# A change to a kernel

A Trainium2 kernel in raw Bass. Each change is traced through the code before it is run; then its result is given, and at the end why.

## The inputs

From the reference program:

~~~python
kernel_name = 'mk_gnn_preln_d1_gnn_r8_0f360e'
_drawn_inputs = setup_inputs
def setup_inputs(seed: int=0):
    np.random.seed(seed)
    _w = jnp.asarray
    def _rec_inputs():
        import jax
        import jax.numpy as jnp
        _gk = jax.random.key(seed)
        x = -0.0009044 + 1 * jax.random.normal(jax.random.fold_in(_gk, 1), (12500, 16), jnp.float32)
        src = jax.random.randint(jax.random.fold_in(_gk, 2), (400000,), 0, 12500, jnp.int32)
        dst = jnp.minimum((12500 * jax.random.uniform(jax.random.fold_in(_gk, 3), (400000,)) ** 2.0).astype(jnp.int32), 99999)
        _o = jnp.argsort(dst, stable=True)
        src = src[_o]
        dst = dst[_o]
        edge_attr_64 = -2.32664e-05 + 0.999985 * jax.random.normal(jax.random.fold_in(_gk, 12), (400000, 64), jnp.float32)
        edge_weight1 = jax.random.uniform(jax.random.fold_in(_gk, 13), (400000, 1), jnp.float32, 0.0, 1)
        return (x, src, dst, edge_attr_64, edge_weight1)
    x, src, dst, edge_attr_64, edge_weight1 = _rec_inputs()
    def _L0_gnn_setup():
        import jax, jax.numpy as jnp
        import numpy as np
        N_NODES = 12500
        N_EDGES = 800000
        H = 16
        RF_DIM = 64
        key = jax.random.key(seed)
        ks = jax.random.split(key, 7)
        feat = jax.random.normal(ks[0], (N_NODES, H), dtype=jnp.float32)
        review_feat = jax.random.normal(ks[1], (N_EDGES, RF_DIM), dtype=jnp.float32)
        edge_w = jax.random.uniform(ks[2], (N_EDGES, 1), dtype=jnp.float32)
        src_idx = jax.random.randint(ks[3], (N_EDGES,), 0, N_NODES, dtype=jnp.int32)
        dst_idx = jax.random.randint(ks[4], (N_EDGES,), 0, N_NODES, dtype=jnp.int32)
        b1 = float(np.sqrt(6.0 / (H + H)))
        W_node = jax.random.uniform(ks[5], (H, H), minval=-b1, maxval=b1, dtype=jnp.float32)
        b2 = float(np.sqrt(6.0 / (H + RF_DIM)))
        W_review = jax.random.uniform(ks[6], (H, RF_DIM), minval=-b2, maxval=b2, dtype=jnp.float32)
        return {'feat': feat, 'review_feat': review_feat, 'edge_w': edge_w, 'src_idx': src_idx, 'dst_idx': dst_idx, 'W_node': W_node, 'W_review': W_review}
    _L0_gnn_all = _L0_gnn_setup()
    _L0_gnn_in = {k: v for k, v in _L0_gnn_all.items() if k in ('W_node', 'W_review')}
    del _L0_gnn_all
    return {'x': x, 'src': src, 'dst': dst, 'edge_attr_64': edge_attr_64, 'edge_weight1': edge_weight1, 'L0_gnn_W_node': _L0_gnn_in['W_node'], 'L0_gnn_W_review': _L0_gnn_in['W_review']}
def setup_inputs(seed=0):
    import zlib
    import numpy as np
    out = dict(_drawn_inputs(seed))
    spreads = {}
    factors = {}
    for name, (base, spread) in spreads.items():
        noise = np.random.default_rng([zlib.crc32(name.encode()), seed]).standard_normal(out[name].shape)
        drawn = base * np.exp(spread * noise) if base else spread * noise
        out[name] = jnp.asarray(drawn.astype(out[name].dtype))
    for name, factor in factors.items():
        out[name] = (out[name] * factor).astype(out[name].dtype)
    return out
~~~

## The kernel

This version passes the check below. Parts that the changes do not touch are left out, as marked.

~~~python
from contextlib import ExitStack
import concourse.bass as bass
from concourse import mybir
ALU = mybir.AluOpType
ACT = mybir.ActivationFunctionType
AX = mybir.AxisListType
F32 = mybir.dt.float32
I32 = mybir.dt.int32
F16 = mybir.dt.float16
U8 = mybir.dt.uint8
P = 128
J = 5
GROUP = J * P
WINDOW = 64
EPS = 1e-5
BANK = 512
LISTS = 125
CHUNK = 25 * P
GATHERED = 8
SORTED = 17
GROUPS = LISTS // J
CHUNKS = 98
NA = 4
LOW = NA * P
STEPS = 16
RANKS = P // STEPS
WIDTH = (4, 6, 7, 7, 7, 8, 8, 8, 8, 8, 8, 8, 7, 7, 6, 5)
BACK = (12.0, 10.0, 12.0, 13.0, 12.0, 14.5, 15.0, 15.5, 16.25, 17.5, 17.0, 16.5, 15.0, 16.0, 14.0, 13.0)
WIDEST = 8
BITS = 3
HALF = WIDEST // 2
UPPERS = [sum(w > HALF for w in WIDTH[:x]) for x in range(STEPS + 1)]
SHIFT = 2 * NA
ROUNDS_SRC = 12
ZERO = 64
def start_of(j):
    x = j // RANKS
    return int(min(max((49 * (2 * j + 1)) / 128 - BACK[x], 0) // 1, CHUNKS - NA * WIDTH[x]))
START = [start_of(j) for j in range(P)]
BLOCKS = STEPS // 2
COLS = 2 * RANKS
HOT = COLS * LISTS + 4
SCALE = 8192.0
ROUNDER = float(3 << 22)
RS = 5
RP = 6
FIRST = 4
FIRST0 = 8
PER_STEPS = STEPS - FIRST
SUMS = [[]] + [list(range(25 * (x - 1) // 15, 25 * x // 15)) for x in range(1, STEPS)]
PER_PHASE = PER_STEPS + GROUPS
PER_FIRST = STEPS - FIRST0
assert PER_STEPS % RP == 0
def slot_of(x):
    return (x - FIRST) % RP
def slot_no(q):
    return slot_of(FIRST0 + q)
def first_in(slot):
    return [q for q in range(RP) if slot_no(q) == slot][0]
def step_of(g):
    return [y for y in range(STEPS) if g in SUMS[y]][0]
def place_p(x):
    return x - FIRST + sum(len(SUMS[y]) for y in range(x))
def place_s(g, last):
    return (0 if last else max(0, step_of(g) - FIRST + 1)) + g
def bass_gnn_preln(
    nc: bass.Bass,
    x: bass.AP,
# ... lines 69 to 75 left out
):
    N, H = x.shape
    E, R = edge_attr.shape
    F = R + H
    FS = R + 2 * H
    C = LISTS
    NP = N // C
    TILES = E // P
    NG = TILES // J
    NQ = GATHERED * GROUPS
    NSG = SORTED * GROUPS
    QT = GATHERED * LISTS
    NPAD = CHUNKS * P
    assert E == C * CHUNK and TILES == (GATHERED + SORTED) * LISTS and N == C * NP
    assert N <= NPAD <= N + WINDOW and NQ == (SORTED - 1) * PER_STEPS + PER_FIRST
    h_ext = nc.dram_tensor("h_ext", (2 * NPAD, H), F32, kind="Internal").ap()
    low_dram = nc.dram_tensor("low_dram", (1, SORTED * P * LISTS + 4), F16, kind="Internal").ap()
    base_dram = nc.dram_tensor("base_dram", (2, NG), F32, kind="Internal").ap()
    BLOCK = 32
    QB = NPAD // (4 * BLOCK)
    ROUNDS = 7
    RB = QB // ROUNDS
    LAST = (N - 3 * QB * BLOCK) // BLOCK
    REST_ROWS = N - (3 * QB + LAST) * BLOCK
    assert QB == ROUNDS * RB and 0 < REST_ROWS and QB - RB < LAST < QB
    def by_blocks(dram, sbuf, low, high):
        for q in range(4):
            end = high if q < 3 else min(high, LAST)
            first = q * QB
            yield (dram[(first + low) * BLOCK:(first + end) * BLOCK, :].rearrange("(k p) f -> p k f", p=BLOCK),
                   sbuf[q * BLOCK:(q + 1) * BLOCK, low:end, :])
        if high == QB:
            yield (dram[N - REST_ROWS:N, :], sbuf[3 * BLOCK:3 * BLOCK + REST_ROWS, LAST, :])
    with ExitStack() as ctx:
        def sb(name, shape, dt=F32):
            return ctx.enter_context(nc.sbuf_tensor(name, shape, dt))
        def sem(name):
            return ctx.enter_context(nc.semaphore(name))
# ... lines 114 to 116 left out
        rel_t = sb("rel_t", [P, TILES])
# ... lines 118 to 148 left out
        vals_s = mid[:, 0:RS * J * FS].rearrange("p (s j f) -> p s j f", s=RS, f=FS)
        sel_s = mid[:, RS * J * FS:RS * J * (FS + WINDOW)].rearrange("p (s j w) -> p s j w", s=RS, w=WINDOW)
# ... lines 151 to 156 left out
        vals_p = sb("vals_p", [P, RP, J, F])
        sel_p = sb("sel_p", [P, RP, J, WINDOW])
        hit_p = sb("hit_p", [P, RP, J, WINDOW], F16)
# ... lines 160 to 169 left out
        rel_p = sb("rel_p", [P, RP, J, 2], F16)
# ... lines 171 to 189 left out
        found = [ctx.enter_context(nc.psum_tensor(f"found{i}", [P, 2 * BANK], F32)) for i in range(2)]
        seg = [ctx.enter_context(nc.psum_tensor(f"seg{i}", [P, BANK], F32)) for i in range(2)]
        edge_h = [ctx.enter_context(nc.psum_tensor(f"edge_h{i}", [P, BANK], F32)) for i in range(2)]
        HP = J * 2 * H
# ... lines 194 to 229 left out
        NEXT = 20
# ... lines 231 to 248 left out
        h_in = [sem(f"h_in{s}") for s in range(RP)]
        rel_s_in = sem("rel_s_in")
        rel_p_in = sem("rel_p_in")
        hit_s_in = sem("hit_s_in")
        hit_p_in = sem("hit_p_in")
        sel_s_in = sem("sel_s_in")
        sel_p_in = sem("sel_p_in")
        summed_s = sem("summed_s")
        summed_p = sem("summed_p")
        acc_step = sem("acc_step")
# ... lines 259 to 267 left out
        PARTS = 4
# ... lines 269 to 271 left out
        FIRST_WGT = len(idx_parts)
        FIRST_W = FIRST_WGT + len(tile_parts)
        FIRST_POS = FIRST_W + 1
        FIRST_LOW = FIRST_POS + len(rank_parts)
        FIRST_REL = FIRST_LOW + len(rank_parts)
        TURNS = FIRST_REL + len(tile_parts)
        TURNED = 4
        PART_F = H // TURNED
        def groups_unsorted(x):
            return SUMS[x + 1] if x + 1 < STEPS else []
        def seg_p(x):
            return seg[x % 2][0:F, 0:WINDOW]
        def seg_s(g):
            x = step_of(g)
            n = 1 + g - SUMS[x][0]
            return seg[x % 2][0:FS, n * WINDOW:(n + 1) * WINDOW]
        def edge_of(g):
            x = step_of(g)
            n = g - SUMS[x][0]
            return edge_h[(x + 1) % 2][:, n * HP:(n + 1) * HP]
        def groups_of(slot):
            return -(-(NQ - first_in(slot)) // RP)
        def loads_of(slot):
            return groups_of(slot) + 1
        def turned_ranks(i):
            return turn_bank[i].rearrange("p (f l) -> p l f", l=P)[:, 0:C, :]
        def passes_on(eng):
            eng.wait_ge(reach_done, 1)
            return eng.value_load(reach_i[0:1, 0:1], min_val=1, max_val=ROUNDS_SRC * (N // WINDOW + 1))
        @block.sync
        def _(sp):
# ... lines 303 to 313 left out
            for i in range(2):
                sp.dma_start(h_ext[i * NPAD + N:(i + 1) * NPAD, :], zeros[0:NPAD - N, :]).then_inc(h_second, 16)
            sp.dma_start(low_dram[:, SORTED * P * LISTS:], zeros[0:1, 0:2].bitcast(F16)).then_inc(low_stored, 16)
            sp.wait_ge(h_done, 1)
            sp.dma_start(h_ext[0:N, :].rearrange("(p i) f -> p i f", p=C), xc).then_inc(h_stored, 16)
            sp.dma_start(h_ext[NPAD:NPAD + N, :].rearrange("(p i) f -> p i f", p=C), xc).then_inc(h_second, 16)
            sp.wait_ge(h_stored, 16)
            sp.wait_ge(h_second, 3 * 16)
            sp.wait_ge(made, 1)
            def load_low(u, b, slot):
                nc.sync.dma_start(low_all[:, slot, :], low_dram[:, bass.ds(u * (P * LISTS) + b * (COLS * LISTS), HOT)].to_broadcast([P, HOT])
                             ).then_inc(low_in[slot], 16)
            def load_s(u, g):
                rows = edge_attr[bass.ds((u + GATHERED) * (LISTS * P) + g * GROUP, GROUP), :]
                sp.dma_start(vals_s[:, g % RS, :, 0:R], rows.rearrange("(j e) f -> e j f", j=J)).then_inc(ea_s[g % RS], 16)
            def load_p(q, slot):
                rows = edge_attr[bass.ds(q * GROUP, GROUP), :]
                sp.dma_start(vals_p[:, slot, :, 0:R], rows.rearrange("(j e) f -> e j f", j=J)).then_inc(ea_p[slot], 16)
            end = sp.alloc_register("end_sp")
            sp.reg_mov(end, 1 << 20)
            with sp.Fori(0, end) as ps:
# ... lines 335 to 337 left out
                sp.dma_start(h_rows.rearrange("p (k f) -> p k f", f=H),
                             h_ext[bass.ds(roll * (SHIFT * P), NPAD), :].rearrange("(k p) f -> p k f", p=P)).then_inc(h_back, 16)
                for q in range(RP):
                    load_p(q, slot_no(q))
                sp.wait_ge(digits_made, 2)
                for g in range(RS):
                    load_s(0, g)
                def low_ahead(u, x, next_u):
                    b = x // 2
                    sp.wait_ge(hot_in, ps * (SORTED * BLOCKS) + u * BLOCKS + b + 1)
                    sp.sem_inc(begun_sp, 1)
                    if b + 2 < BLOCKS:
                        load_low(u, b + 2, b % 2)
                    else:
                        load_low(next_u, b + 2 - BLOCKS, b % 2)
                def sums_p(q, x):
                    sp.wait_ge(summed_p, ps * NQ + q + 1)
                    sp.sem_inc(begun_sp, 1)
                    load_p(q + RP, slot_of(x))
                def sums_s(u, g):
                    sp.wait_ge(summed_s, ps * NSG + u * GROUPS + g + 1)
                    sp.sem_inc(begun_sp, 1)
                    if g + RS < GROUPS:
                        load_s(u, g + RS)
                    else:
                        load_s(u + 1, g + RS - GROUPS)
                for step in range(STEPS):
                    if step % 2 == 0:
                        low_ahead(0, step, 1)
                    if step >= FIRST0:
                        sums_p(step - FIRST0, step)
                with sp.Fori(0, SORTED - 1) as t:
                    u_next = sp.snap((t + 2) % SORTED)
                    for step in range(STEPS):
                        if step % 2 == 0:
                            low_ahead(t + 1, step, u_next)
                        if step >= FIRST:
                            sums_p(t * PER_STEPS + (PER_FIRST + step - FIRST), step)
                        for g in SUMS[step]:
                            sums_s(t, g)
                sp.wait_ge(ranks_turned, ps * (TURNED * SORTED) + TURNED * SORTED)
# ... lines 379 to 393 left out
            for slot in range(RP):
                loads = sp.snap(loops * (loads_of(slot) * 16))
                sp.wait_ge(ea_p[slot], loads)
                sp.sem_inc(begun_sp, 1)
            stored = 0
# ... lines 399 to 405 left out
        def _(pool):
# ... lines 407 to 426 left out
            nc.gpsimd.memset(turn_i[:], 0).then_inc(made, 1)
            nc.gpsimd.memset(acc, 0.0).then_inc(acc_step, 1)
            pool.wait_ge(h_stored, 16)
            pool.wait_ge(placed, FIRST_WGT)
            end = pool.alloc_register("end_pool")
            pool.reg_mov(end, 1 << 20)
            with pool.Fori(0, end) as ps:
# ... lines 434 to 441 left out
                for q in range(NQ):
                    if q >= RP:
                        pool.wait_ge(summed_p, ps * NQ + (q - RP + 1))
                        pool.sem_inc(begun_pool, 1)
                    for j in range(J):
                        pool.indirect_dma_start(
                            vals_p[:, slot_no(q), j, R:F], None, h_ext,
                            bass.IndirectOffsetOnAxis(ap=idx_t[:, q * J + j:q * J + j + 1], axis=0),
                        ).then_inc(h_in[slot_no(q)], 16)
                pool.wait_ge(reach_done, ps + 1)
                pool.sem_inc(begun_pool, 1)
                pool.reg_load(end, reach_i[0:1, 0:1])
        @block.scalar
        def _(act):
            act.wait_ge(src_in, 16)
            nc.scalar.copy(src_f[:, GATHERED * P:], src_i[:, GATHERED * P:]).then_inc(src_float, 1)
            act.wait_ge(var_done, 1)
            nc.scalar.activation(stat[:, 2, :], stat[:, 1, :], ACT.Sqrt, scale=1.0 / (SCALE * SCALE)).then_inc(std_done, 1)
            act.wait_ge(rest_in, 16)
            nc.scalar.copy(src_f[:, 0:GATHERED * P], src_i[:, 0:GATHERED * P]).then_inc(src_float, 1)
            def place(n, dest, blocks):
                act.wait_ge(turned, n + 1)
                nc.scalar.copy(dest, turn_bank[n % 4][:, 0:blocks * C].rearrange("p (k c) -> p k c", c=C)).then_inc(placed, 1)
            act.wait_ge(made, 1)
            by_list = idx_t[:].rearrange("p (k c) -> p k c", c=C)
# ... lines 467 to 471 left out
            act.wait_ge(turned, FIRST_W + 1)
            nc.scalar.copy(w_cols[:, 0:H], turn_bank[FIRST_W % 4][0:FS, 0:H]).then_inc(placed, 1)
            for i, (k, m) in enumerate(rank_parts):
                n = FIRST_POS + i
                act.wait_ge(turned, n + 1)
                nc.scalar.copy(pos_t[:, k:k + m, :, :],
                               turn_bank[n % 4][:, 0:m * C].rearrange("p (k l) -> p k l", l=C).unsqueeze(3).to_broadcast([P, m, C, 2])).then_inc(placed, 1)
            for i, (k, m) in enumerate(rank_parts):
                place(FIRST_LOW + i, low_sb[:, k:k + m, :], m)
# ... lines 481 to 498 left out
            with act.Fori(0, end) as ps:
                def weigh(sel, hit, tile):
                    for j in range(J):
                        last = nc.scalar.activation(sel[:, j, :], hit[:, j, :], ACT.Copy, scale=wgt_t[:, bass.ds(tile + j, 1)])
                    return last
                def rel_of_p(q, x):
                    nc.scalar.copy(rel_p[:, slot_of(x)], rel_t[:, bass.ds(q * J, J)].unsqueeze(2).to_broadcast([P, J, 2])).then_inc(rel_p_in, 1)
                def rel_of_s(u, g):
                    nc.scalar.copy(rel_s[:, g % RS], rel_t[:, bass.ds(u * LISTS + (QT + g * J), J)].unsqueeze(2).to_broadcast([P, J, 2])
                                   ).then_inc(rel_s_in, 1)
                def sel_of_p(q, x):
                    act.wait_ge(hit_p_in, ps * NQ + q + 1)
                    weigh(sel_p[:, slot_of(x)], hit_p[:, slot_of(x)], q * J).then_inc(sel_p_in, 1)
                def sel_of_s(u, g):
                    act.wait_ge(hit_s_in, ps * NSG + u * GROUPS + g + 1)
                    weigh(sel_s[:, g % RS], hit_s[:, g % RS], u * LISTS + (QT + g * J)).then_inc(sel_s_in, 1)
                def place_h(u, g):
                    act.wait_ge(unsorted, ps * NSG + u * GROUPS + SUMS[step_of(g)][-1] + 1)
                    nc.scalar.copy(vals_s[:, g % RS, :, R:FS],
                                   edge_of(g).rearrange("p (q f) -> p q f", f=2 * H)).then_inc(h_placed, 1)
                def round_ranks(u):
                    for i in range(TURNED):
                        act.wait_ge(ranks_turned, ps * (TURNED * SORTED) + u * TURNED + i + 1)
                        nc.scalar.copy(by_rank[:, :, 0, i * PART_F:(i + 1) * PART_F], turned_ranks(i)).then_inc(rank_top, 1)
                act.wait_ge(pass_open, ps + 1)
                for step in range(STEPS):
                    if FIRST0 <= step + 3 < STEPS:
                        rel_of_p(step + 3 - FIRST0, step + 3)
                    if step + 3 >= STEPS:
                        for g in SUMS[step + 3 - STEPS]:
                            rel_of_s(0, g)
                    if FIRST0 <= step + 2 < STEPS:
                        sel_of_p(step + 2 - FIRST0, step + 2)
                round_ranks(0)
                with act.Fori(0, SORTED - 1) as t:
                    for step in range(STEPS):
                        if step > 1:
                            for g in SUMS[step]:
                                place_h(t, g)
                        if FIRST <= step + 3 < STEPS:
                            rel_of_p(t * PER_STEPS + (PER_FIRST + step + 3 - FIRST), step + 3)
                        for g in SUMS[(step + 3) % STEPS]:
                            rel_of_s(t if step + 3 < STEPS else t + 1, g)
                        if step == 0:
                            for g in SUMS[1]:
                                sel_of_s(t, g)
                            for g in SUMS[1]:
                                place_h(t, g)
                        if FIRST <= step + 2 < STEPS:
                            sel_of_p(t * PER_STEPS + (PER_FIRST + step + 2 - FIRST), step + 2)
                        if step + 2 < STEPS:
                            for g in SUMS[step + 2]:
                                sel_of_s(t, g)
# ... lines 552 to 568 left out
        def _(dve):
            steps = [0]
            def link(ins):
                steps[0] += 1
                ins.then_inc(chain, 1)
                dve.wait_ge(chain, steps[0])
# ... lines 575 to 590 left out
            nc.vector.scalar_tensor_tensor(out=xc, in0=xc, scalar=0.0,
                                           in1=stat[:, 3, :].unsqueeze(2).to_broadcast([C, NP, H]),
                                           op0=ALU.max, op1=ALU.mult).then_inc(h_done, 1)
            here, there = key_a, key_b
            width = 2
# ... lines 596 to 649 left out
            def hot_column(k, a):
                return nc.vector.tensor_scalar(hot[:, k, a, :], low_all[:, k, :], own[:, a:a + 1], None, ALU.is_equal)
# ... lines 652 to 667 left out
            with dve.Fori(0, end) as ps:
                def make_hot(u, x):
                    b = x // 2 + 1
                    if x % 2 == 0:
                        ahead = ps * (SORTED * BLOCKS // 2 * 16) + u * (BLOCKS // 2 * 16) + (b // 2 * 16 + 16)
                        dve.wait_ge(low_in[b % 2], ahead)
                        hot_column(b % 2, 0)
                        hot_column(b % 2, 1)
                    else:
                        hot_column(b % 2, 2)
                        hot_column(b % 2, 3).then_inc(hot_in, 1)
                def mark(u):
                    nc.vector.tensor_tensor(bits[:], digit_now[:, bass.ds(u, 1), :].rearrange("p o j -> p (o j)").unsqueeze(1).to_broadcast([C, BITS, P]),
                                            bit_no[:].unsqueeze(2).to_broadcast([C, BITS, P]), ALU.bitwise_and).then_inc(bits_in, 1)
                    nc.vector.tensor_tensor(valid[:], digit_now[:, bass.ds(u, 1), :].rearrange("p o j -> p (o j)"), limit[:], ALU.is_lt).then_inc(bits_in, 1)
                def bit_of(x, k, blocks):
                    return bits[:, k, x * RANKS:(x + 1) * RANKS].unsqueeze(2).unsqueeze(3).to_broadcast([C, RANKS, blocks, H])
                def rows_of(x, low, high):
                    return found[x % 2][0:C, :].rearrange("p (j b f) -> p j b f", j=RANKS, f=H)[:, :, low:high, :]
                def copy_upper(u, x):
                    dve.wait_ge(found_in, ps * (SORTED * STEPS) + u * STEPS + (x + 1))
                    if x == 0:
                        dve.wait_ge(bits_in, ps * (2 * SORTED) + u * 2 + 2)
                    dve.sem_inc(begun_dve, 1)
                    if WIDTH[x] > HALF:
                        nc.vector.copy_predicated(rows_of(x, 0, WIDTH[x] - HALF), bit_of(x, 2, WIDTH[x] - HALF), rows_of(x, HALF, WIDTH[x])).then_inc(upper_in, 1)
                def copy_pair(u, x):
                    if WIDTH[x] > HALF:
                        dve.wait_ge(upper_in, ps * (SORTED * UPPERS[STEPS]) + u * UPPERS[STEPS] + UPPERS[x + 1])
                    dve.sem_inc(begun_dve, 1)
                    nc.vector.copy_predicated(rows_of(x, 0, 2), bit_of(x, 1, 2), rows_of(x, 2, 4)).then_inc(pair_in, 1)
                def copy_one(u, x):
                    dve.wait_ge(pair_in, ps * (SORTED * STEPS) + u * STEPS + (x + 1))
                    dve.sem_inc(begun_dve, 1)
                    nc.vector.copy_predicated(rows_of(x, 0, 1), bit_of(x, 0, 1), rows_of(x, 1, 2)).then_inc(one_in, 1)
                def keep_valid(u, x):
                    dve.wait_ge(one_in, ps * (SORTED * STEPS) + u * STEPS + (x + 1))
                    nc.vector.tensor_tensor(found_h[:, x * RANKS:(x + 1) * RANKS, :], rows_of(x, 0, 1).rearrange("p j b f -> p j (b f)"),
                                            valid[:, x * RANKS:(x + 1) * RANKS].unsqueeze(2).to_broadcast([C, RANKS, H]), ALU.mult).then_inc(chosen, 1)
                def find_hits(hit, rel):
                    return nc.vector.tensor_tensor(hit.rearrange("p j (w i) -> p j w i", i=2),
                                                   edge_no[:, 0:WINDOW].rearrange("p (w i) -> p w i", i=2).unsqueeze(1).to_broadcast([P, J, WINDOW // 2, 2]),
                                                   rel.unsqueeze(2).to_broadcast([P, J, WINDOW // 2, 2]), ALU.is_equal)
                def hits_p(q, x):
                    dve.wait_ge(rel_p_in, ps * NQ + q + 1)
                    find_hits(hit_p[:, slot_of(x)], rel_p[:, slot_of(x)]).then_inc(hit_p_in, 1)
                def hits_s(u, g):
                    dve.wait_ge(rel_s_in, ps * NSG + u * GROUPS + g + 1)
                    find_hits(hit_s[:, g % RS], rel_s[:, g % RS]).then_inc(hit_s_in, 1)
                def make_perm(u, g):
                    pairs = pos_t[:, bass.ds(u, 1), g * J:(g + 1) * J, :].rearrange("p o q i -> p (o q) i")
                    nc.vector.tensor_tensor(perm[:, g % RS].rearrange("p q (e i) -> p q e i", i=2),
                                            edge_no[:].rearrange("p (e i) -> p e i", i=2).unsqueeze(1).to_broadcast([P, J, P // 2, 2]),
                                            pairs.unsqueeze(2).to_broadcast([P, J, P // 2, 2]),
                                            ALU.is_equal).then_inc(perm_in, 1)
                def add_p(q, x, before):
                    base = dve.value_load(base_row[0:1, bass.ds(q, 1)], min_val=0, max_val=N)
                    dve.wait_ge(summed_p, ps * NQ + q + 1)
                    dve.wait_ge(acc_step, before)
                    window = acc[0:F, bass.ds(base, WINDOW)]
                    nc.vector.scalar_tensor_tensor(out=window, in0=seg_p(x),
                                                   scalar=count_p[0:F, 0:1], in1=window, op0=ALU.mult, op1=ALU.add).then_inc(acc_step, 1)
                def add_s(u, g, before):
                    base = dve.value_load(base_row[0:1, bass.ds(u * GROUPS + (NQ + g), 1)], min_val=0, max_val=N)
                    dve.wait_ge(summed_s, ps * NSG + u * GROUPS + SUMS[step_of(g)][-1] + 1)
                    dve.wait_ge(acc_step, before)
                    window = acc[:, bass.ds(base, WINDOW)]
                    nc.vector.scalar_tensor_tensor(out=window, in0=seg_s(g),
                                                   scalar=count_s[0:FS, 0:1], in1=window, op0=ALU.mult, op1=ALU.add).then_inc(acc_step, 1)
                def split_ranks(u):
                    for i in range(TURNED):
                        dve.wait_ge(ranks_turned, ps * (TURNED * SORTED) + u * TURNED + i + 1)
                        dve.wait_ge(rank_top, ps * (TURNED * SORTED) + u * TURNED + i + 1)
                        fs = slice(i * PART_F, (i + 1) * PART_F)
                        nc.vector.tensor_tensor(by_rank[:, :, 1, fs], turned_ranks(i), by_rank[:, :, 0, fs], ALU.subtract).then_inc(rank_in, 1)
                added = ps * NG + 1
                mark(0)
                for step in range(STEPS):
                    if step:
                        copy_upper(0, step - 1)
                    make_hot(0, step)
                    if step:
                        copy_pair(0, step - 1)
                        if step > FIRST0:
                            add_p(step - 1 - FIRST0, step - 1, added + (step - 1 - FIRST0))
                        copy_one(0, step - 1)
                    if FIRST0 <= step + 2 < STEPS:
                        hits_p(step + 2 - FIRST0, step + 2)
                    if step:
                        keep_valid(0, step - 1)
                copy_upper(0, STEPS - 1)
# ... lines 759 to 765 left out
                with dve.Fori(0, SORTED - 1) as t:
                    added_t = dve.snap(ps * NG + t * PER_PHASE + (PER_FIRST + 1))
                    u = t + 1
                    def add_of_p(x):
                        if x < FIRST:
                            return
                        if SUMS[x]:
                            dve.wait_ge(summed_s, ps * NSG + t * GROUPS + SUMS[x][-1] + 1)
                            dve.sem_inc(begun_dve, 1)
                        add_p(t * PER_STEPS + (PER_FIRST + x - FIRST), x, added_t + place_p(x))
                    def add_of_s(x, n):
                        if n < len(SUMS[x]):
                            add_s(t, SUMS[x][n], added_t + place_s(SUMS[x][n], False))
# ... lines 779 to 781 left out
                    for step in range(STEPS):
# ... lines 783 to 793 left out
                        if step:
                            keep_valid(u, step - 1)
                            add_of_s(step - 1, 0)
                        if FIRST <= step + 2 < STEPS:
                            hits_p(t * PER_STEPS + (PER_FIRST + step + 2 - FIRST), step + 2)
                        if step:
                            add_of_s(step - 1, 1)
                        if step + 2 < STEPS:
# ... lines 802 to 816 left out
                def after(ins):
                    nxt[0] += 1
                    ins.then_inc(next_step, 1)
                    dve.wait_ge(next_step, ps * NEXT + nxt[0])
                    dve.sem_inc(begun_dve, 1)
                for g in SUMS[1]:
                    hits_s(u, g)
                for step in range(STEPS + 1):
                    if step + 1 < STEPS:
                        for g in groups_unsorted(step + 1):
                            if g >= RS:
                                dve.wait_ge(unsorted, ps * NSG + u * GROUPS + g - RS + 1)
                            make_perm(u, g)
                    if step == 0:
                        nc.vector.tensor_tensor(beyond, digit0[:], width_row[0:C, :].unsqueeze(1).to_broadcast([C, SORTED, P]), ALU.is_ge
                                                ).then_inc(next_step, 1)
                    if step == 1:
                        dve.wait_ge(next_step, ps * NEXT + 1)
                        nc.vector.tensor_reduce(over[0:C, 0:1], beyond.rearrange("p u j -> p (u j)"), AX.X, ALU.max).then_inc(over_found, 1)
                    if step == 4:
                        dve.wait_ge(over_all, ps + 1)
# ... lines 838 to 892 left out
        def _(pe):
            pe.wait_ge(ident_done, 1)
            turns = [0]
            def turn_blocks(tiles):
                n = turns[0]
                turns[0] += 1
                if n >= 4:
                    pe.wait_ge(placed, n - 3)
                for q, tile in enumerate(tiles):
                    last = nc.tensor.transpose(turn_bank[n % 4][:, q * C:(q + 1) * C], tile, ident[0:C, 0:C])
                last.then_inc(turned, 1)
            pe.wait_ge(src_float, 2)
            for k, m in idx_parts:
# ... lines 906 to 910 left out
            pe.wait_ge(placed, FIRST_W - 3)
            nc.tensor.transpose(turn_bank[FIRST_W % 4][0:FS, 0:H], w_rows[:], ident[0:H, 0:H]).then_inc(turned, 1)
            turns[0] += 1
            pe.wait_ge(pos_done, 1)
# ... lines 915 to 925 left out
            with pe.Fori(0, end) as ps:
                def look_up(u, x, parts_left=None):
                    if x % 2 == 0:
                        pe.wait_ge(hot_in, ps * (SORTED * BLOCKS) + u * BLOCKS + (x // 2 + 1))
                    if x >= 2:
                        pe.wait_ge(chosen, ps * (SORTED * STEPS) + u * STEPS + (x - 1))
                    for r in range(RANKS):
                        if parts_left is not None and r % (RANKS // 2) == 0:
                            pe.wait_ge(rank_in, parts_left + 1 + r // (RANKS // 2))
                        col = ((x % 2) * RANKS + r) * LISTS
                        first = START[x * RANKS + r]
                        n = WIDTH[x] * H
                        for a in range(NA):
                            for part in range(2):
                                rows = table[:, part, first + a:first + a + NA * (WIDTH[x] - 1) + 1:NA, :]
                                last = nc.tensor.matmul(found[x % 2][:, r * P:r * P + n], hot[:, x // 2 % 2, a, col:col + P], rows,
                                                        start=(a == 0 and part == 0), stop=(a == NA - 1 and part == 1), skip_group_check=True)
                    last.then_inc(found_in, 1)
                def turn_ranks(u):
                    pe.wait_ge(chosen, ps * (SORTED * STEPS) + u * STEPS + STEPS)
                    for i in range(TURNED):
                        for f in range(PART_F):
                            last = nc.tensor.transpose(turn_bank[i][:, f * P:f * P + C], found_h[:, :, i * PART_F + f], ident[0:C, 0:C])
                        last.then_inc(ranks_turned, 1)
                def unsort(u, g):
                    pe.wait_ge(perm_in, ps * NSG + u * GROUPS + g + 1)
                    for q in range(J):
                        last = nc.tensor.matmul(edge_of(g)[:, q * 2 * H:(q + 1) * 2 * H], perm[:, g % RS, q, :],
                                                by_rank[:, g * J + q].rearrange("p i f -> p (i f)"), start=True, stop=True)
                    last.then_inc(unsorted, 1)
                def sum_p(q, turn_of_slot, x):
                    pe.wait_ge(sel_p_in, ps * NQ + q + 1)
                    slot = slot_of(x)
                    pe.wait_ge(ea_p[slot], ps * (loads_of(slot) * 16) + turn_of_slot * 16 + 16)
                    pe.wait_ge(h_in[slot], ps * (groups_of(slot) * J * 16) + turn_of_slot * (J * 16) + J * 16)
                    for j in range(J):
                        last = nc.tensor.matmul(seg_p(x), vals_p[:, slot, j, :], sel_p[:, slot_of(x), j, :],
                                                start=(j == 0), stop=(j == J - 1))
                    last.then_inc(summed_p, 1)
                def sum_s(u, g):
                    pe.wait_ge(sel_s_in, ps * NSG + u * GROUPS + g + 1)
                    pe.wait_ge(ea_s[g % RS], ps * (NSG // RS * 16) + u * (GROUPS // RS * 16) + (g // RS * 16 + 16))
                    pe.wait_ge(h_placed, ps * NSG + u * GROUPS + g + 1)
                    for j in range(J):
                        last = nc.tensor.matmul(seg_s(g), vals_s[:, g % RS, j, :], sel_s[:, g % RS, j, :],
                                                start=(j == 0), stop=(j == J - 1))
                    last.then_inc(summed_s, 1)
                def bank_free(before, x, last):
                    if x >= 2 and SUMS[x - 2]:
                        pe.wait_ge(acc_step, before + place_s(SUMS[x - 2][-1], last) + 1)
                pe.wait_ge(pass_open, ps + 1)
                pe.wait_ge(table_done, ps + 1)
                for step in range(STEPS):
                    look_up(0, step)
                    if step - 2 >= FIRST0:
                        pe.wait_ge(acc_step, ps * NG + (1 + step - 1 - FIRST0))
                    if step >= FIRST0:
                        q = step - FIRST0
                        sum_p(q, (q - first_in(slot_of(step))) // RP, step)
                turn_ranks(0)
                with pe.Fori(0, SORTED - 1) as t:
                    added_t = pe.snap(ps * NG + t * PER_PHASE + (PER_FIRST + 1))
                    for step in range(STEPS):
# ... lines 989 to 991 left out
                        for g in groups_unsorted(step):
                            unsort(t, g)
                        bank_free(added_t, step, False)
                        if step >= FIRST:
                            q = PER_FIRST + step - FIRST
                            sum_p(t * PER_STEPS + q, t * (PER_STEPS // RP) + (q - first_in(slot_of(step))) // RP, step)
                        for g in SUMS[step]:
                            sum_s(t, g)
                    turn_ranks(t + 1)
                pe.wait_ge(rank_in, ps * (TURNED * SORTED) + TURNED * SORTED)
                for step in range(STEPS):
# ... lines 1003 to 1007 left out
                    if step == 2:
                        pe.wait_ge(over_found, ps + 1)
                        nc.tensor.matmul(found[0][:, 0:1], ones[0:C, :], over[0:C, 0:1], start=True, stop=True).then_inc(over_all, 1)
                pe.wait_ge(reach_done, ps + 1)
                pe.sem_inc(begun_pe, 1)
                pe.reg_load(end, reach_i[0:1, 0:1])
            loops = passes_on(pe)
            pe.wait_ge(acc_step, loops * NG + 1)
            for r in range(ROUNDS):
                for q in range(4):
                    first = (q * QB + r * RB) * BLOCK
                    last = nc.tensor.matmul(result[r][q * BLOCK:(q + 1) * BLOCK, 0:RB * BLOCK], w_cols[:],
                                            acc[:, first:first + RB * BLOCK], start=True, stop=True,
                                            tile_position=(0, q * BLOCK))
                last.then_inc(product, 1)
_INS = ["x", "src", "dst", "edge_attr_64", "edge_weight1", "L0_gnn_W_node", "L0_gnn_W_review"]
_OUTS = [((12500, 16), "float32")]
def kernel(**inputs):
# ... lines 1026 to 1031 left out
    for name in _INS:
        a = _np.ascontiguousarray(inputs[name])
        arrays[f"in_{name}_dram"] = a
        args.append(nc.dram_tensor(f"in_{name}_dram", a.shape, _mybir.dt.from_np(a.dtype), kind="ExternalInput").ap())
    for i, (shape, dtype) in enumerate(_OUTS):
        dt = _mybir.dt.from_np(_np.dtype(dtype))
        args.append(nc.dram_tensor(f"out_{i}_dram", shape, dt, kind="ExternalOutput").ap())
# ... lines 1039 to 1043 left out
~~~

## The check

Each version is built for the chip and then run in the instruction-level simulator with its race detector on. The run must end, and the outputs must be finite and agree with the reference within bounds. A version can fail by a data race, a semaphore race, a deadlock, NaN or inf, wrong values, a read of memory that it has not written, or a refusal by the build. The simulator fills memory that was never written with NaN and refuses most reads of bytes that still belong to an earlier tile.

## Change 1, to the kernel above

~~~diff
--- before.py
+++ after.py
@@ -44,25 +44,23 @@
 ROUNDER = float(3 << 22)
 RS = 5
 RP = 6
-FIRST = 4
-FIRST0 = 8
-PER_STEPS = STEPS - FIRST
+P_STEPS = [2, 3, 4, 6, 7, 8, 9, 10, 12, 13, 14, 15]
+FIRST_STEPS = [8, 9, 10, 11, 12, 13, 14, 15]
+PER_STEPS = len(P_STEPS)
+PER_FIRST = len(FIRST_STEPS)
 SUMS = [[]] + [list(range(25 * (x - 1) // 15, 25 * x // 15)) for x in range(1, STEPS)]
 PER_PHASE = PER_STEPS + GROUPS
-PER_FIRST = STEPS - FIRST0
 assert PER_STEPS % RP == 0
-def slot_of(x):
-    return (x - FIRST) % RP
-def slot_no(q):
-    return slot_of(FIRST0 + q)
+def slot_of(q):
+    return (q - PER_FIRST) % RP
 def first_in(slot):
-    return [q for q in range(RP) if slot_no(q) == slot][0]
+    return [q for q in range(RP) if slot_of(q) == slot][0]
 def step_of(g):
     return [y for y in range(STEPS) if g in SUMS[y]][0]
 def place_p(x):
-    return x - FIRST + sum(len(SUMS[y]) for y in range(x))
+    return P_STEPS.index(x) + sum(len(SUMS[y]) for y in range(x))
 def place_s(g, last):
-    return (0 if last else max(0, step_of(g) - FIRST + 1)) + g
+    return (0 if last else sum(y <= step_of(g) for y in P_STEPS)) + g
 def bass_gnn_preln(
     nc: bass.Bass,
     x: bass.AP,
@@ -338,7 +336,7 @@
                 sp.dma_start(h_rows.rearrange("p (k f) -> p k f", f=H),
                              h_ext[bass.ds(roll * (SHIFT * P), NPAD), :].rearrange("(k p) f -> p k f", p=P)).then_inc(h_back, 16)
                 for q in range(RP):
-                    load_p(q, slot_no(q))
+                    load_p(q, slot_of(q))
                 sp.wait_ge(digits_made, 2)
                 for g in range(RS):
                     load_s(0, g)
@@ -350,10 +348,10 @@
                         load_low(u, b + 2, b % 2)
                     else:
                         load_low(next_u, b + 2 - BLOCKS, b % 2)
-                def sums_p(q, x):
+                def sums_p(q, slot):
                     sp.wait_ge(summed_p, ps * NQ + q + 1)
                     sp.sem_inc(begun_sp, 1)
-                    load_p(q + RP, slot_of(x))
+                    load_p(q + RP, slot)
                 def sums_s(u, g):
                     sp.wait_ge(summed_s, ps * NSG + u * GROUPS + g + 1)
                     sp.sem_inc(begun_sp, 1)
@@ -364,15 +362,17 @@
                 for step in range(STEPS):
                     if step % 2 == 0:
                         low_ahead(0, step, 1)
-                    if step >= FIRST0:
-                        sums_p(step - FIRST0, step)
+                    if step in FIRST_STEPS:
+                        q = FIRST_STEPS.index(step)
+                        sums_p(q, slot_of(q))
                 with sp.Fori(0, SORTED - 1) as t:
                     u_next = sp.snap((t + 2) % SORTED)
                     for step in range(STEPS):
                         if step % 2 == 0:
                             low_ahead(t + 1, step, u_next)
-                        if step >= FIRST:
-                            sums_p(t * PER_STEPS + (PER_FIRST + step - FIRST), step)
+                        if step in P_STEPS:
+                            q = PER_FIRST + P_STEPS.index(step)
+                            sums_p(t * PER_STEPS + q, slot_of(q))
                         for g in SUMS[step]:
                             sums_s(t, g)
                 sp.wait_ge(ranks_turned, ps * (TURNED * SORTED) + TURNED * SORTED)
@@ -445,9 +445,9 @@
                         pool.sem_inc(begun_pool, 1)
                     for j in range(J):
                         pool.indirect_dma_start(
-                            vals_p[:, slot_no(q), j, R:F], None, h_ext,
+                            vals_p[:, slot_of(q), j, R:F], None, h_ext,
                             bass.IndirectOffsetOnAxis(ap=idx_t[:, q * J + j:q * J + j + 1], axis=0),
-                        ).then_inc(h_in[slot_no(q)], 16)
+                        ).then_inc(h_in[slot_of(q)], 16)
                 pool.wait_ge(reach_done, ps + 1)
                 pool.sem_inc(begun_pool, 1)
                 pool.reg_load(end, reach_i[0:1, 0:1])
@@ -501,14 +501,14 @@
                     for j in range(J):
                         last = nc.scalar.activation(sel[:, j, :], hit[:, j, :], ACT.Copy, scale=wgt_t[:, bass.ds(tile + j, 1)])
                     return last
-                def rel_of_p(q, x):
-                    nc.scalar.copy(rel_p[:, slot_of(x)], rel_t[:, bass.ds(q * J, J)].unsqueeze(2).to_broadcast([P, J, 2])).then_inc(rel_p_in, 1)
+                def rel_of_p(q, slot):
+                    nc.scalar.copy(rel_p[:, slot], rel_t[:, bass.ds(q * J, J)].unsqueeze(2).to_broadcast([P, J, 2])).then_inc(rel_p_in, 1)
                 def rel_of_s(u, g):
                     nc.scalar.copy(rel_s[:, g % RS], rel_t[:, bass.ds(u * LISTS + (QT + g * J), J)].unsqueeze(2).to_broadcast([P, J, 2])
                                    ).then_inc(rel_s_in, 1)
-                def sel_of_p(q, x):
+                def sel_of_p(q, slot):
                     act.wait_ge(hit_p_in, ps * NQ + q + 1)
-                    weigh(sel_p[:, slot_of(x)], hit_p[:, slot_of(x)], q * J).then_inc(sel_p_in, 1)
+                    weigh(sel_p[:, slot], hit_p[:, slot], q * J).then_inc(sel_p_in, 1)
                 def sel_of_s(u, g):
                     act.wait_ge(hit_s_in, ps * NSG + u * GROUPS + g + 1)
                     weigh(sel_s[:, g % RS], hit_s[:, g % RS], u * LISTS + (QT + g * J)).then_inc(sel_s_in, 1)
@@ -522,21 +522,24 @@
                         nc.scalar.copy(by_rank[:, :, 0, i * PART_F:(i + 1) * PART_F], turned_ranks(i)).then_inc(rank_top, 1)
                 act.wait_ge(pass_open, ps + 1)
                 for step in range(STEPS):
-                    if FIRST0 <= step + 3 < STEPS:
-                        rel_of_p(step + 3 - FIRST0, step + 3)
+                    if step + 3 in FIRST_STEPS:
+                        q = FIRST_STEPS.index(step + 3)
+                        rel_of_p(q, slot_of(q))
                     if step + 3 >= STEPS:
                         for g in SUMS[step + 3 - STEPS]:
                             rel_of_s(0, g)
-                    if FIRST0 <= step + 2 < STEPS:
-                        sel_of_p(step + 2 - FIRST0, step + 2)
+                    if step + 2 in FIRST_STEPS:
+                        q = FIRST_STEPS.index(step + 2)
+                        sel_of_p(q, slot_of(q))
                 round_ranks(0)
                 with act.Fori(0, SORTED - 1) as t:
                     for step in range(STEPS):
                         if step > 1:
                             for g in SUMS[step]:
                                 place_h(t, g)
-                        if FIRST <= step + 3 < STEPS:
-                            rel_of_p(t * PER_STEPS + (PER_FIRST + step + 3 - FIRST), step + 3)
+                        if step + 3 in P_STEPS:
+                            q = PER_FIRST + P_STEPS.index(step + 3)
+                            rel_of_p(t * PER_STEPS + q, slot_of(q))
                         for g in SUMS[(step + 3) % STEPS]:
                             rel_of_s(t if step + 3 < STEPS else t + 1, g)
                         if step == 0:
@@ -544,8 +547,9 @@
                                 sel_of_s(t, g)
                             for g in SUMS[1]:
                                 place_h(t, g)
-                        if FIRST <= step + 2 < STEPS:
-                            sel_of_p(t * PER_STEPS + (PER_FIRST + step + 2 - FIRST), step + 2)
+                        if step + 2 in P_STEPS:
+                            q = PER_FIRST + P_STEPS.index(step + 2)
+                            sel_of_p(t * PER_STEPS + q, slot_of(q))
                         if step + 2 < STEPS:
                             for g in SUMS[step + 2]:
                                 sel_of_s(t, g)
@@ -708,9 +712,9 @@
                     return nc.vector.tensor_tensor(hit.rearrange("p j (w i) -> p j w i", i=2),
                                                    edge_no[:, 0:WINDOW].rearrange("p (w i) -> p w i", i=2).unsqueeze(1).to_broadcast([P, J, WINDOW // 2, 2]),
                                                    rel.unsqueeze(2).to_broadcast([P, J, WINDOW // 2, 2]), ALU.is_equal)
-                def hits_p(q, x):
+                def hits_p(q, slot):
                     dve.wait_ge(rel_p_in, ps * NQ + q + 1)
-                    find_hits(hit_p[:, slot_of(x)], rel_p[:, slot_of(x)]).then_inc(hit_p_in, 1)
+                    find_hits(hit_p[:, slot], rel_p[:, slot]).then_inc(hit_p_in, 1)
                 def hits_s(u, g):
                     dve.wait_ge(rel_s_in, ps * NSG + u * GROUPS + g + 1)
                     find_hits(hit_s[:, g % RS], rel_s[:, g % RS]).then_inc(hit_s_in, 1)
@@ -748,11 +752,13 @@
                     make_hot(0, step)
                     if step:
                         copy_pair(0, step - 1)
-                        if step > FIRST0:
-                            add_p(step - 1 - FIRST0, step - 1, added + (step - 1 - FIRST0))
+                        if step - 1 in FIRST_STEPS:
+                            q = FIRST_STEPS.index(step - 1)
+                            add_p(q, step - 1, added + q)
                         copy_one(0, step - 1)
-                    if FIRST0 <= step + 2 < STEPS:
-                        hits_p(step + 2 - FIRST0, step + 2)
+                    if step + 2 in FIRST_STEPS:
+                        q = FIRST_STEPS.index(step + 2)
+                        hits_p(q, slot_of(q))
                     if step:
                         keep_valid(0, step - 1)
                 copy_upper(0, STEPS - 1)
@@ -767,12 +773,12 @@
                     added_t = dve.snap(ps * NG + t * PER_PHASE + (PER_FIRST + 1))
                     u = t + 1
                     def add_of_p(x):
-                        if x < FIRST:
+                        if x not in P_STEPS:
                             return
                         if SUMS[x]:
                             dve.wait_ge(summed_s, ps * NSG + t * GROUPS + SUMS[x][-1] + 1)
                             dve.sem_inc(begun_dve, 1)
-                        add_p(t * PER_STEPS + (PER_FIRST + x - FIRST), x, added_t + place_p(x))
+                        add_p(t * PER_STEPS + (PER_FIRST + P_STEPS.index(x)), x, added_t + place_p(x))
                     def add_of_s(x, n):
                         if n < len(SUMS[x]):
                             add_s(t, SUMS[x][n], added_t + place_s(SUMS[x][n], False))
@@ -794,8 +800,9 @@
                         if step:
                             keep_valid(u, step - 1)
                             add_of_s(step - 1, 0)
-                        if FIRST <= step + 2 < STEPS:
-                            hits_p(t * PER_STEPS + (PER_FIRST + step + 2 - FIRST), step + 2)
+                        if step + 2 in P_STEPS:
+                            q = PER_FIRST + P_STEPS.index(step + 2)
+                            hits_p(t * PER_STEPS + q, slot_of(q))
                         if step:
                             add_of_s(step - 1, 1)
                         if step + 2 < STEPS:
@@ -953,22 +960,25 @@
                         last = nc.tensor.matmul(edge_of(g)[:, q * 2 * H:(q + 1) * 2 * H], perm[:, g % RS, q, :],
                                                 by_rank[:, g * J + q].rearrange("p i f -> p (i f)"), start=True, stop=True)
                     last.then_inc(unsorted, 1)
-                def sum_p(q, turn_of_slot, x):
+                parts_p = ((0, 32), (32, 64), (64, 80))
+                parts_s = ((0, 32), (32, 64), (64, 96))
+                def sum_p(q, slot, turn_of_slot, x):
                     pe.wait_ge(sel_p_in, ps * NQ + q + 1)
-                    slot = slot_of(x)
                     pe.wait_ge(ea_p[slot], ps * (loads_of(slot) * 16) + turn_of_slot * 16 + 16)
                     pe.wait_ge(h_in[slot], ps * (groups_of(slot) * J * 16) + turn_of_slot * (J * 16) + J * 16)
                     for j in range(J):
-                        last = nc.tensor.matmul(seg_p(x), vals_p[:, slot, j, :], sel_p[:, slot_of(x), j, :],
-                                                start=(j == 0), stop=(j == J - 1))
+                        for low, high in parts_p:
+                            last = nc.tensor.matmul(seg_p(x)[low:high, :], vals_p[:, slot, j, low:high], sel_p[:, slot, j, :],
+                                                    start=(j == 0), stop=(j == J - 1))
                     last.then_inc(summed_p, 1)
                 def sum_s(u, g):
                     pe.wait_ge(sel_s_in, ps * NSG + u * GROUPS + g + 1)
                     pe.wait_ge(ea_s[g % RS], ps * (NSG // RS * 16) + u * (GROUPS // RS * 16) + (g // RS * 16 + 16))
                     pe.wait_ge(h_placed, ps * NSG + u * GROUPS + g + 1)
                     for j in range(J):
-                        last = nc.tensor.matmul(seg_s(g), vals_s[:, g % RS, j, :], sel_s[:, g % RS, j, :],
-                                                start=(j == 0), stop=(j == J - 1))
+                        for low, high in parts_s:
+                            last = nc.tensor.matmul(seg_s(g)[low:high, :], vals_s[:, g % RS, j, low:high], sel_s[:, g % RS, j, :],
+                                                    start=(j == 0), stop=(j == J - 1))
                     last.then_inc(summed_s, 1)
                 def bank_free(before, x, last):
                     if x >= 2 and SUMS[x - 2]:
@@ -977,11 +987,11 @@
                 pe.wait_ge(table_done, ps + 1)
                 for step in range(STEPS):
                     look_up(0, step)
-                    if step - 2 >= FIRST0:
-                        pe.wait_ge(acc_step, ps * NG + (1 + step - 1 - FIRST0))
-                    if step >= FIRST0:
-                        q = step - FIRST0
-                        sum_p(q, (q - first_in(slot_of(step))) // RP, step)
+                    if step - 2 in FIRST_STEPS:
+                        pe.wait_ge(acc_step, ps * NG + (1 + FIRST_STEPS.index(step - 2) + 1))
+                    if step in FIRST_STEPS:
+                        q = FIRST_STEPS.index(step)
+                        sum_p(q, slot_of(q), (q - first_in(slot_of(q))) // RP, step)
                 turn_ranks(0)
                 with pe.Fori(0, SORTED - 1) as t:
                     added_t = pe.snap(ps * NG + t * PER_PHASE + (PER_FIRST + 1))
@@ -992,9 +1002,9 @@
                         for g in groups_unsorted(step):
                             unsort(t, g)
                         bank_free(added_t, step, False)
-                        if step >= FIRST:
-                            q = PER_FIRST + step - FIRST
-                            sum_p(t * PER_STEPS + q, t * (PER_STEPS // RP) + (q - first_in(slot_of(step))) // RP, step)
+                        if step in P_STEPS:
+                            q = PER_FIRST + P_STEPS.index(step)
+                            sum_p(t * PER_STEPS + q, slot_of(q), t * (PER_STEPS // RP) + (q - first_in(slot_of(q))) // RP, step)
                         for g in SUMS[step]:
                             sum_s(t, g)
                     turn_ranks(t + 1)
~~~

### Trace

1. The diff, in order.
- Constants: `P_STEPS` (12 steps, 2, 3, 4 and 6..15) and `FIRST_STEPS` (8..15) replace `FIRST` and `FIRST0`. `slot_of` takes q, and `place_p` and `place_s` count through the list.
- Sync: `load_p` and `sums_p` take slots from q. Touches `vals_p`, `ea_p`, `summed_p`.
- Pool: gather slot from `slot_of(q)`. Touches `vals_p`, `h_in`.
- Scalar: `rel_of_p` and `sel_of_p` run under list membership. Touches `rel_p`, `sel_p`, `rel_p_in`, `sel_p_in`.
- Vector: `hits_p`, `add_p`, `add_of_p` by list. Touches `hit_p`, `hit_p_in`, `acc_step`.
- Tensor: `sum_p` and `sum_s` split each matmul into output pieces of 32 (the last one 16 for p). Touches `seg`, `summed_p`, `summed_s`.

2. Counts. `PER_STEPS` = 12, `PER_FIRST` = 8, and 12 % 6 = 0. NQ = 8·25 = 200 = 16·12 + 8, so both asserts hold.

3. Do slots move? The old `slot_no(q)` = (8+q-4)%6 = (q+4)%6, and the new one is (q-8)%6, the same. q = 0 gives slot 4, q = 2 gives 0, q = 8 gives 0, q = 19 gives 5. `load_p(q + RP, slot)` reuses the same slot because 6 is the period, and t·12 does not shift it. The loads, gathers and turn counts agree.

4. `acc_step` order. `SUMS` is [], [0], [1,2], [3,4], [5], [6,7], [8,9], [10], and so on. `place_p(2)` = 0+1 = 1, after `place_s(0)` = 0. `place_s(1)` = 1+1 = 2, `place_s(2)` = 3, `place_p(3)` = 1+3 = 4. Step 5 has no p: `place_s(7)` = 3+7 = 10, and `place_p(6)` = 3+8 = 11. At the end, `place_s(24)` = 12+24 = 36 = `PER_PHASE`-1. The chain has no gap.

5. PSUM. Can step 2's p output overwrite step 14's in `seg[0]` before it is added? `bank_free` issues no wait at x = 2 because `SUMS[0]` is empty. In front stands `turn_ranks`, which waits for all 16 `chosen` of the phase. `keep_valid` for step 13 and step 14's `add_of_s` calls precede the last keep on the vector queue, which is FIFO. The order of step 14's p add sits in lines left out. `sum_s` already wrote this bank at step 2 under the same order. At step 4, `bank_free` waits for `place_s(2)`+1 = 4 counts, which cover the p add of step 2.

6. Split matmuls. p pieces cover 32+32+16 = 80 = F, and s pieces 3·32 = 96 = FS. Each output starts at 0, 32 or 64, and lhsT has 128 partitions and 32 or 16 columns. Does a `start` clear a neighbour's bits? The Trainium skill's PSUM page puts the zero region at the bank times the quadrants written. Each piece owns its quadrant, so j = 1..4 accumulate properly. Matmuls complete in program order by the TensorE page, so `last.then_inc` covers all pieces. These calls give no `tile_position`, while `result` gives one. The TensorE page says the column tile must match the output's start partition; whether the builder derives it is not shown.

7. Producers for the moved steps. Each p group needs a rel at step x-3, hits and sel at x-2, and a sum at x. For x = 3 the rel falls at step 0, hits and sel at step 1. For x = 4 they fall at 1 and 2. For x = 2, hits and sel fall at step 0, and rel at step -1.

8. Does anything issue the rel of x = 2? In the loop the guard is `if step + 3 in P_STEPS:` with step in 0..15, so step+3 runs from 3 to 18 and never equals 2. Unlike the s groups, whose line reads `SUMS[(step + 3) % STEPS]` with `t + 1`, nothing wraps. In the first phase the guard is `step + 3 in FIRST_STEPS`, which covers only q 0..7; its wrapping branch calls `rel_of_s` alone. The printed loop therefore issues 11 p rels a trip where 12 are consumed. Lines 552 to 568 are left out but follow the loop's printed end of step work and are unchanged; the old schedule needed no such rel there.

9. Semaphores in pass 0, trip t = 0. The first phase leaves `rel_p_in` = 8 and `hit_p_in` = 8. Vector step 0 runs `hits_p(8, 0)` and waits for `rel_p_in` ≥ 9. The scalar engine at step 0 issues the rel of x = 3 (q = 9, slot 1), which brings it to 9. The wait passes, but slot 0 holds the rel of q = 2. That is stale and finite, a wrong value for this group. Ordered accesses, so no race: the count 9 comes after the older scalar reads.

10. Middle: the rel of x = 4 at scalar step 1 makes 10, which the hits of x = 3 at vector step 1 want. The scalar's `sel_of_p` of x = 3 follows that rel in the same step. Each hit borrows the next group's rel, and work advances. Step 5 has no p: the rel of x = 6 at scalar step 3 makes 11, and the hits of x = 4 at vector step 2 want 11. The scalar at step 2 has rel x = 5 absent from the list, and then `sel_of_p` for x = 4, waiting for `hit_p_in` ≥ 11.

11. So step 10's claim that work advances fails already at x = 4. Scalar at step 2: rels issued are 8 + x3 + x4 = 10. It then waits at `sel_of_p(10, 2)` for `hit_p_in` ≥ 11. Vector at step 2 runs `hits_p` with q = 10 and waits for `rel_p_in` ≥ 11. The 11th rel belongs to x = 6, scalar step 3, behind the blocked wait. Neither can move. Even if this gap were absent, the trip would end with 19 rels against a wait for 20.

12. Could another engine raise `rel_p_in`? The only increment printed is in `rel_of_p` on the scalar engine. The tensor engine stops at step 4 for `sel_p_in`, sync and pool then stop at `summed_p`.

13. Remaining: reuse of `sel_p` and `hit_p` slots. Slot 0 for x = 2 follows q = 2, whose sum was awaited by the vector's `add_p` before these hits. That closes.

14. Weighing. The circular wait between scalar step 2 and vector step 2 in the first trip is certain on every schedule. The stale rel of q = 8 gives wrong numbers, but the run never reaches an output to compare. A refusal over the missing tile position is possible but unsupported. The forecast is a hang.

Verdict before the run: it deadlocks (chance of passing: 3 in 100).

### Result

The version deadlocked.

~~~text
DeadlockException: Deadlock detected!
simulate(): machine quiescent with 41 timeline(s) still parked — deadlock:
  core 0 I-11976: parked on SemWait { wait: SyncWait { sync_type: semaphore, id: 154, ant_name: Some("h_placed"), wait_mode: sem_ge_reg, wait_value: None, wait_reg: Some("PE_tmp_11773") }, receive_overhead_ns: 29 }
  core 0 I-1292: parked on SemWait { wait: SyncWait { sync_type: semaphore, id: 179, ant_name: Some("summed_p"), wait_mode: sem_ge_reg, wait_value: None, wait_reg: Some("Pool_tmp_1289") }, receive_overhead_ns: 8 }
  core 0 I-305: parked on SemWait { wait: SyncWait { sync_type: semaphore, id: 178, ant_name: Some("summed_s"), wait_mode: sem_ge_reg, wait_value: None, wait_reg: Some("SP_tmp_302") }, receive_overhead_ns: 0 }
[cut]
~~~

## Trying a fix

Trace steps 8 and 11 found it: x = 2's missing rel blocks `sel_of_p(10, 2)`. Scalar never reaches step 3's `place_h`, so PE parks on `h_placed`, SP on `summed_s` and Pool on `summed_p`; the message prints no counts and is cut before any scalar or vector line.

~~~diff
--- before.py
+++ after.py
@@ -538,4 +538,6 @@
                             for g in SUMS[step]:
                                 place_h(t, g)
+                        if step == 0:
+                            rel_of_p(t * PER_STEPS + PER_FIRST, slot_of(PER_FIRST))
                         if step + 3 in P_STEPS:
                             q = PER_FIRST + P_STEPS.index(step + 3)
~~~

Each trip now issues 12 rels in order of q, and 8 + 16·12 = 200 = `NQ`, so the next pass keeps its base. Issuing at step 0 avoids an extra rel on the last trip. Slot 0's older hits were awaited in `sel_of_p`. Scalar step 0 likely needs nothing from vector step 0 beforehand. The left-out vector lines and the split matmuls' values, never yet compared, remain the risk. Chance of passing: 85 in 100.

The patched version passed the check.

The run confirms that the missing rel was the fault, and that the split matmuls give values within bounds; the patched version was not run on a chip. The patch cures the fault and keeps the whole change. It gives up one step of lookahead: this rel comes two steps before its sum, where the others have three. Scalar's step 15 before each trip would also do, if the last trip issued none. The forecast's "needs nothing from vector step 0" rests on left-out lines.

## Why change 1 failed

A wait on a count needs enough increments, and no increment that the count needs may sit behind a wait that needs the waiter's result. The rule comes from the scalar queue's program order: no later rel can pass a blocked `sel_of_p`. In the earlier kernel the first p step of a trip was 4, which `step + 3` reached, and the p steps had no gap. The semaphore counts are the code's own, so a chip would hang too (not run).

The trace in hindsight. The forecast was right, by the right cause; steps 8 and 11 decided it.

Step 1 is false: "2, 3, 4 and 6..15" would be 13 steps; the list omits 11 and has 12. Step 10's "work advances" was corrected in step 11. Step 12 is false: "stops at step 4 for `sel_p_in`" should be step 3 on `h_placed`, and "sync and pool then stop at `summed_p`" is wrong for sync, which waits on `summed_s`.

Step 5 leaned on left-out lines. The patched version settles that the builder accepts the split matmuls without `tile_position`. It also lacks the stale rel of step 9, since q = 8 now gets its own.

To carry over. When a software-pipelined loop moves work to an earlier step, check for each lookahead guard such as `step + 3` that the first new step is still reached, and compare increments with waits per trip. Borrowed counts run out: here, without a gap in the step list, the hits of the trip's last p step would still have waited for a rel that sits behind the scalar's `sel_of_p` of that step. The gap at step 5 brings the deadlock forward to x = 4.
